# A change to a kernel

A Trainium2 kernel in raw Bass. Each change is traced through the code before it is run; then its result is given, and at the end why.

## The inputs

From the reference program:

~~~python
kernel_name = 'mk_seq_postln_d1_jaxref_r8_e10f01'
~~~

The reference program's inputs, by name, type and shape:

~~~text
L0_attn_x: float32 [8, 512, 128]
L0_attn_Wq: float32 [128, 128]
L0_attn_bq: float32 [128]
L0_attn_Wk: float32 [128, 128]
L0_attn_bk: float32 [128]
L0_attn_Wv: float32 [128, 128]
L0_attn_bv: float32 [128]
L0_attn_Wo: float32 [128, 128]
L0_attn_bo: float32 [128]
L0_attn_phase_modulators: float32 [16, 16]
L0_attn_interference_weights: float32 [16]
L0_ffn_index_b: int32 [256]
L0_ffn_index_t: int32 [256]
L0_ffn_sw1: float32 [64, 128]
L0_ffn_sb1: float32 [64]
L0_ffn_sw2: float32 [64, 128]
L0_ffn_sb2: float32 [64]
L0_ffn_sw3: float32 [128, 64]
L0_ffn_sb3: float32 [128]
L0_ffn_s_ln_g: float32 [64]
L0_ffn_s_ln_b: float32 [64]
L0_ffn_sg_w: float32 [1, 128]
L0_ffn_sg_b: float32 [1]
L0_ffn_eg_w: float32 [8, 128]
L0_ffn_eg_b: float32 [8]
L0_ffn_exp_bias: float32 [8]
L0_ffn_ew1: float32 [8, 64, 128]
L0_ffn_eb1: float32 [8, 64]
L0_ffn_ew2: float32 [8, 64, 128]
L0_ffn_eb2: float32 [8, 64]
L0_ffn_ew3: float32 [8, 128, 64]
L0_ffn_eb3: float32 [8, 128]
L0_ffn_sel_ln_g: float32 [64]
L0_ffn_sel_ln_b: float32 [64]
~~~

## The kernel

This version passes the check below. Parts that the changes do not touch are left out, as marked.

~~~python
from contextlib import ExitStack
import numpy as np
import concourse.bass as bass
from concourse import mybir
ALU = mybir.AluOpType
ACT = mybir.ActivationFunctionType
AX = mybir.AxisListType
F32 = mybir.dt.float32
F32R = mybir.dt.float32r
I32 = mybir.dt.int32
I16 = mybir.dt.int16
BF16 = mybir.dt.bfloat16
P = 128
B, S, E = 8, 512, 128
H, D = 16, 8
W = 16
HID = 64
EXPERTS = 8
M = 256
NB = 4
NG = B // NB
T = S // P
GT = NB * T
NT = B * T
UNITS = NG * H
L = 32
# ... lines 27 to 31 left out
NEWTON_STEPS = 3
SLOTS = 3
# ... lines 34 to 59 stand in the diff
def steps_of(u, usual, last):
    return last if u == UNITS - 1 else usual
# ... lines 62 to 66 left out
A = D + 1
VPAD = (SLOTS - 1) * A
LOOP_TILES, LOOP_CHUNKS = 2, GT // 2
TAIL_TILES, TAIL_CHUNKS = 4, GT // 4
HALF = TAIL_CHUNKS // 2
KERR = 2.7e-18 * 1e6
COS_ONE = 2.0 ** -12 / KERR * 0.99
B_LINKS = 5
# ... lines 75 to 84 stand in the diff
            return ctx.enter_context(nc.sbuf_tensor(name, shape, dt))
        def sem(name):
            return ctx.enter_context(nc.semaphore(name))
        x_group = sb("x_group", [P, NB * S])
        comb = sb("comb", [P, NT, E])
        s_t = sb("s_t", [P, 2, T * NB * S])
        x_rows = s_t[:, 1, 0:NT * E].rearrange("p (j e) -> p j e", e=E)
        probs = sb("probs", [P, 2, T * NB * S])
# ... lines 93 to 99 left out
        v_pad = sb("v_pad", [P, 2, GT, A + 2 * VPAD])
        r_z = sb("r_z", [P, GT * SLOTS])
        x_y = sb("x_y", [P, X_COLS])
        x_p = sb("x_p", [P, X_COLS])
# ... lines 104 to 110 stand in the diff
        w_head = sb("w_head", [P, 2, 3, L])
        b_head = sb("b_head", [P, 2, 3])
        c2 = sb("c2", [P, W, H])
        c2_head = sb("c2_head", [P, 1, W])
        iw = sb("iw", [P, W])
        half_pi = sb("half_pi", [P, 1])
# ... lines 117 to 119 left out
        sw12_t = sb("sw12_t", [P, 2 * HID])
        sw3 = comb[:, NT - 3:NT - 1, :].rearrange("p a (c h) -> p a c h", h=HID)
        sw3_t = sb("sw3_t", [P, 2, P])
        rows = sb("rows", [P, 5, E])
        BO, SB12, SB3, LN_S, LN_X = range(5)
        class Chunk:
# ... lines 126 to 131 left out
            def part(self, t0, k):
                return Chunk(k, [b[:, t0:t0 + k, :] for b in self.buffers])
# ... lines 134 to 143 left out
        x_bo = x_group[:].rearrange("p (k e) -> p k e", e=E)
# ... lines 145 to 150 left out
        MT = M // P
        EC = EXPERTS * HID // P
# ... lines 153 to 158 left out
        tail = new_chunk(GT + 2 * MT, from_tail_memory)
        rest, moe = tail.part(0, GT), tail.part(GT, 2 * MT)
        ew = scratch(3 * EC * P).rearrange("p (i c d) -> p i c d", i=3, c=EC)
        ew_t = scratch((3 * EC + 1) * P).rearrange("p (c d) -> p c d", d=P)
        eb12 = scratch(2 * EXPERTS * HID).rearrange("p (i n) -> p i n", i=2)
        zx = scratch(MT * (EC + 1) * P).rearrange("p (j c n) -> p j c n", j=MT, c=EC + 1)
        G = 1 + EXPERTS
        gate_rows = scratch(P)
        gate_t = scratch(G)
# ... lines 168 to 171 left out
        gates = scratch(MT * G).rearrange("p (j g) -> p j g", j=MT)
        biased = scratch(MT * EXPERTS).rearrange("p (j g) -> p j g", j=MT)
        chosen = scratch(MT * EXPERTS).rearrange("p (j g) -> p j g", j=MT)
# ... lines 175 to 180 stand in the diff
        bound = probs[:, 1, 4 * W * H:]
# ... lines 182 to 193 left out
        psum = ctx.enter_context(nc.psum_tensor("psum", [P, 8, S], F32))
# ... lines 195 to 198 left out
        def products_of(v, wg):
            return psum[:, 7, :] if wg == NWG - 1 else o_ps[(v * (NWG - 1) + wg) % 2]
        names = ("x_loaded x2_loaded sw3_zeroed w_loaded ffw_loaded pm_loaded xg_loaded masks_zeroed b_loaded masks_ready xn_stored "
                 "i_loaded i_ready e_loaded e_zeroed ew_turned ew_ready gathered scattered m_pe m_dve m_act "
                 "x_squared b_step st_shared  r_ready r_max ones_ready w_summed bound_chain flag_ready "
                 "c_free c_staged c_proj c_qkv c_vturned c_v c_scores c_angle c_cos c_max c_exp c_sum c_turned "
# ... lines 205 to 211 stand in the diff
        x_dram = a["L0_attn_x"].rearrange("b (t p) e -> p (b t) e", p=P)
        out_dram = a["out"].rearrange("b (t p) e -> p (b t) e", p=P)
        x1_dram = a["x1"].rearrange("(j p) e -> p j e", p=P)
        def on_all(ap, n):
            return ap.rearrange("(o n) -> o n", o=1).broadcast_to([P, n])
# ... lines 217 to 223 stand in the diff
        class Linked:
            def __init__(self, dve, chain, base):
# ... lines 226 to 231 left out
        C_TILE = W * C_WAVE
        C_UNIT = T * C_TILE
# ... lines 234 to 332 left out
        def _(sp):
# ... lines 334 to 360 left out
                sp.dma_start(loop_chunk.xr, x_dram[:, tile, :]).then_inc(s["xr_loaded"], 16)
                sp.wait_ge(s["x1_ready"], k + 1)
                sp.dma_start(x1_dram[:, tile, :], loop_chunk.x1).then_inc(s["x1_stored"], 16)
                sp.wait_ge(s["y2_ready"], k + 2)
                sp.dma_start(out_dram[:, tile, :], loop_chunk.y).then_inc(s["out_stored"], 16)
            tile = slice(GT - LOOP_TILES, GT)
            sp.dma_start(loop_chunk.xr, x_dram[:, tile, :]).then_inc(s["xr_loaded"], 16)
# ... lines 368 to 374 left out
            sp.dma_start(x1_dram[:, tile, :], loop_chunk.x1).then_inc(s["x1_stored"], 16)
# ... lines 376 to 387 left out
            sp.dma_start(out_dram[:, tile, :], loop_chunk.y).then_inc(s["out_stored"], 16)
            for ready, act_ready, dram, src, stored in (("x1_ready", "x1_act", x1_dram, rest.x1, "x1_stored"),
# ... lines 390 to 394 left out
                sp.dma_start(dram[:, GT + n:NT, :], src[:, n:GT, :]).then_inc(s[stored], 16)
            sp.wait_ge(s["x1_stored"], ALL_STORED)
            sp.wait_ge(s["out_stored"], ALL_STORED)
        @block.gpsimd
        def _(pool):
# ... lines 400 to 405 stand in the diff
                                    pattern=[[-1, P]], channel_multiplier=1).then_inc(s["masks_ready"], 1)
            def stage(n, p, done=s["staged"]):
# ... lines 408 to 412 left out
            def rstd_pool(k, norm):
                ch, n, base = loop_chunk, k * NORMS + norm + 1, (k * NORMS + norm) * 4
# ... lines 415 to 426 left out
                pool.wait_ge(s["rstd_chain"], base + 3)
                nc.gpsimd.tensor_tensor(var, var, t, ALU.add).then_inc(s["rstd_chain"], 1)
                pool.wait_ge(s["rstd_chain"], base + 4)
                nc.gpsimd.tensor_tensor(y, var, minus_half[:], ALU.pow).then_inc(s["rstd_ready"], 1)
            def add_rows(ch, k, loaded):
# ... lines 432 to 444 stand in the diff
            stage(0, 0)
# ... lines 446 to 449 left out
            with pool.If(fast == 1):
                def pair_of_units(g, i, last=False):
                    for half in range(2):
# ... lines 453 to 455 left out
                        if g == 1 and half == 0:
                            k = i - H // 2
                            pool.wait_ge(s["comb_done"], H)
                            pool.wait_ge(s["y2_ready"], k + 1)
                            nc.gpsimd.tensor_copy(comb_chunk, comb[:, bass.ds(k * LOOP_TILES, LOOP_TILES), :]) \
                                .then_inc(s["cs_ready"], 1)
# ... lines 462 to 469 stand in the diff
                with pool.Fori(0, H // 2) as i:
# ... lines 471 to 475 left out
            with pool.Else():
# ... lines 477 to 482 left out
                with pool.Fori(0, LOOP_CHUNKS) as k:
                    pool.wait_ge(s["c_free"], UNITS + 1)
                    pool.wait_ge(s["y2_ready"], k + 1)
                    nc.gpsimd.tensor_copy(comb_chunk, comb[:, bass.ds(k * LOOP_TILES, LOOP_TILES), :]) \
                        .then_inc(s["cs_ready"], 1)
                    add_rows(loop_chunk, k, k * 16 + 16)
                    rstd_pool(k, 0)
# ... lines 490 to 503 stand in the diff
                pool.indirect_dma_start(a["out"].rearrange("b t e -> (b t) e"), bass.IndirectOffsetOnAxis(index[:, 2, j:j + 1], 0),
                                        moe.y[:, j, :], None).then_inc(s["scattered"], 16)
            pool.wait_ge(s["scattered"], 16 * MT)
        @block.scalar
        def _(act):
# ... lines 509 to 531 left out
            scales = [act.alloc_register(f"scale{n}") for n in range(2)]
            with act.If(fast == 1):
                for g in range(NG):
                    with act.Fori(g * H // 2, (g + 1) * H // 2) as i:
                        for p in range(2):
                            u = i * 2 + p
                            act.wait_ge(s["st_copied"], u * T + T)
                            for w in range(WA):
                                act.reg_load(scales[(p + w) % 2], c2[0:1, w, bass.ds(u - g * H, 1)].bitcast(I32))
# ... lines 541 to 546 stand in the diff
                cos_act(act)
                with act.Fori(0, LOOP_CHUNKS) as k:
                    exp_of_h(loop_chunk, k)
            def copy_tile(stage, c, done, n=TAIL_TILES):
                ch, k, t0 = chunk_of(c)
                act.wait_ge(s[f"ff_pe{stage}"], k + 1)
                nc.scalar.activation(ch.tt[:, 0:n, :].rearrange("p k e -> p (k e)"), tail_bank(stage, c)[:, 0:n * E], ACT.Copy) \
                    .then_inc(s[done], 1)
            def scale_tiles(src, dst, chunks, done):
                for c in chunks:
                    for j in range(c * TAIL_TILES, (c + 1) * TAIL_TILES):
                        last = nc.scalar.activation(dst[:, j, :], src[:, j, :], ACT.Identity, bias=tail.shift[:, j, :],
                                                    scale=tail.rstd[:, j, :])
                    last.then_inc(s[done], 1)
# ... lines 561 to 563 left out
            act.wait_ge(s["ln_ready"], 1)
            scale_tiles(tail.y, tail.x1, range(HALF, TAIL_CHUNKS), "x1_act")
            for c in range(HALF, TAIL_CHUNKS):
                copy_tile(3, c, "tt_act")
            for c in range(TAIL_CHUNKS):
# ... lines 569 to 574 stand in the diff
            nc.scalar.activation(moe.e, moe.h[:, :, 0:HID], ACT.Sigmoid).then_inc(s["m_act"], 1)
# ... lines 576 to 627 stand in the diff
                return psum[:, 4:8, :] if first and j % 2 else prep
# ... lines 629 to 694 left out
        def tile_of(bank, j, n=E):
            return bank[:, j * E:j * E + n]
        def ff_pe(pe, stage, ch, k, bank, source=None, ready=None):
            if stage == 1:
                for j in range(ch.k):
                    last = nc.tensor.transpose(tile_of(bank, j), source[:, j, :], ident[:])
                last.then_inc(s["ff_pe1"], 1)
            if stage == 2:
                pe.wait_ge(s["ff_dve1"], k + 1)
                for j in range(ch.k):
                    last = nc.tensor.matmul(tile_of(bank, j), ch.tt[:, j, :], w_o[:], start=True, stop=True)
                last.then_inc(s["ff_pe2"], 1)
            if stage == 3:
                pe.wait_ge(*(ready or (s["x1_ready"], k + 1)))
                for j in range(ch.k):
                    last = nc.tensor.transpose(tile_of(bank, j), ch.x1[:, j, :], ident[:])
                last.then_inc(s["ff_pe3"], 1)
            if stage == 4:
                pe.wait_ge(*(ready or (s["ff_dve3"], k + 1)))
                for j in range(ch.k):
                    last = nc.tensor.matmul(tile_of(bank, j), ch.tt[:, j, :], sw12_t[:], start=True, stop=True)
                last.then_inc(s["ff_pe4"], 1)
            if stage == 6:
                pe.wait_ge(s["ff_dve5"], k + 1)
                for j in range(ch.k // 2):
                    last = nc.tensor.transpose(tile_of(bank, j), ch.u[:, 2 * j:2 * j + 2, :].rearrange("p a h -> p (a h)"),
                                               ident[:])
                last.then_inc(s["ff_pe6"], 1)
            if stage == 7:
                pe.wait_ge(s["ff_dve6"], k + 1)
                for j in range(ch.k):
                    last = nc.tensor.matmul(tile_of(bank, j), ch.tt[:, j // 2, :], sw3_t[:, j % 2, :], start=True, stop=True)
                last.then_inc(s["ff_pe7"], 1)
# ... lines 728 to 732 left out
        def tile_stats(ch, src):
            for j in range(ch.k):
                last = nc.vector.bn_stats(ch.stats[:, j, :], src[:, j, :])
            return last
        def rstd_of(link, ch, n):
            var, y, t = ch.var, ch.rstd, ch.nt
            mean_e, sq_e, mean_o, sq_o = (ch.stats[:, :, i:i + 1] for i in (1, 2, 4, 5))
            nc.vector.tensor_tensor(ch.mean, mean_e, mean_o, ALU.add)
            nc.vector.tensor_tensor(t, mean_e, mean_o, ALU.subtract)
            link(nc.vector.tensor_tensor(var, sq_e, sq_o, ALU.add))
            nc.vector.tensor_scalar(ch.mean, ch.mean, 0.5, None, ALU.mult)
            nc.vector.tensor_scalar(var, var, 1.0 / n, EPS, ALU.mult, ALU.add)
            link(nc.vector.scalar_tensor_tensor(out=y, in0=t, scalar=0.25, in1=t, op0=ALU.mult, op1=ALU.mult))
            link(nc.vector.tensor_tensor(var, var, y, ALU.add))
            link(nc.vector.tensor_scalar(t.bitcast(I32), var.bitcast(I32), 1, None, ALU.logical_shift_right))
            link(nc.vector.tensor_scalar(y.bitcast(I32), t.bitcast(I32), -1.0, RSQRT_MAGIC, ALU.mult, ALU.add))
            for _ in range(NEWTON_STEPS):
                link(nc.vector.scalar_tensor_tensor(out=t, in0=y, scalar=-0.5, in1=y, op0=ALU.mult, op1=ALU.mult))
                link(nc.vector.tensor_tensor(t, t, var, ALU.mult))
                link(nc.vector.scalar_tensor_tensor(out=y, in0=t, scalar=1.5, in1=y, op0=ALU.add, op1=ALU.mult))
        def scaled(ch, src, dst):
            for j in range(ch.k):
                last = nc.vector.tensor_scalar(dst[:, j, :], src[:, j, :], ch.mean[:, j, :], ch.rstd[:, j, :],
                                               ALU.subtract, ALU.mult)
            return last
# ... lines 758 to 760 left out
        def ff_dve(dve, stage, ch, k, bank, link):
# ... lines 762 to 793 left out
                nc.vector.tensor_copy(ch.tt[:, 0:ch.k // 2, :], src[:, 0:ch.k // 2, :]).then_inc(s["ff_dve6"], 1)
            if stage == 7:
                dve.wait_ge(s["ff_pe7"], k + 1)
                dve.wait_ge(s["x1b_ready"], k + 1)
                link(nc.vector.tensor_tensor(ch.xb, src, ch.x1b, ALU.add))
                tile_stats(ch, ch.xb).then_inc(s["stats_ready"], 1)
            if stage == 7.5:
                scaled_by_pool(dve, ch, ch.xb, ch.y, k, 2).then_inc(s["y2_ready"], 1)
# ... lines 802 to 821 stand in the diff
        def experts_weights_dve(dve):
# ... lines 823 to 825 left out
            nc.vector.tensor_copy(gate_t, psum[:, 3, 0:G]).then_inc(s["ew_ready"], 1)
        def experts_weights_pe(pe):
            pe.wait_ge(s["e_loaded"], E_LOADS)
            for i in range(3):
# ... lines 830 to 852 stand in the diff
            for j in range(MT):
                for c in range(EC):
                    nc.tensor.transpose(tile_of(psum[:, 4 + j, :], c), zx[:, j, c, :], ident[:])
                last = nc.tensor.transpose(tile_of(psum[:, 6, :], 1 + j), zx[:, j, EC, :], ident[:])
            last.then_inc(s["m_pe"], 1)
# ... lines 858 to 866 left out
        def wide(ap, n):
            return ap.broadcast_to([P, MT, n])
        def two(bank):
            return bank[:, 0:MT * E].rearrange("p (j e) -> p j e", e=E)
        mask = chosen.rearrange("p j (e o) -> p j e o", o=1).broadcast_to([P, MT, EXPERTS, HID])
        def experts_hidden_dve(dve, link):
# ... lines 873 to 881 stand in the diff
                                               wide(eb12[:, i:i + 1, :], EXPERTS * HID), ALU.add)
            link(last)
            dve.wait_ge(s["m_act"], 1)
            scores = gates[:, :, 1:G]
# ... lines 886 to 903 left out
            nc.vector.tensor_tensor(pair, pair, best.broadcast_to([P, MT, 2]), ALU.subtract).then_inc(s["m_dve"], 1)
# ... lines 905 to 915 stand in the diff
            link(nc.vector.tensor_tensor(pair, pair, best.broadcast_to([P, MT, 2]), ALU.mult))
            dve.wait_ge(s["m_pe"], 4)
            nc.vector.tensor_copy(moe.tt[:, 0, :], psum[:, 6, 0:P])
            nc.vector.tensor_copy(zx_t[:, :, EC, :], psum[:, 6, P:(1 + MT) * P].rearrange("p (j e) -> p j e", e=P))
            for j in range(MT):
                last = nc.vector.tensor_copy(zx_t[:, j, 0:EC, :].rearrange("p c n -> p (c n)"), psum[:, 4 + j, :])
            last.then_inc(s["m_dve"], 1)
# ... lines 923 to 933 left out
        def tail_dve(dve):
            link = Linked(dve, s["chain"], LOOP_CHUNKS * CHUNK_LINKS)
            chunks = [chunk_of(c)[:2] for c in range(TAIL_CHUNKS)]
            def src(stage, c):
                return tail_bank(stage, c).rearrange("p (k e) -> p k e", e=E)
# ... lines 939 to 945 stand in the diff
            link(last)
            link(tile_stats(rest, rest.y))
# ... lines 948 to 958 left out
            for c, (ch, k) in enumerate(chunks):
                dve.wait_ge(s["ff_pe4"], k + 1)
                nc.vector.tensor_tensor(ch.h, src(4, c), rows[:, SB12:SB12 + 1, :].broadcast_to([P, ch.k, E]), ALU.add) \
                    .then_inc(s["ff_dve4"], 1)
                dve.wait_ge(s["ff_dve4"], k + 1)
                last = nc.vector.tensor_tensor(ch.u, ch.h[:, :, 0:HID], ch.h[:, :, HID:E], ALU.mult)
            link(last)
# ... lines 966 to 1004 stand in the diff
                pe.wait_ge(s["x_loaded" if g == 0 else "x2_loaded"], 16)
# ... lines 1006 to 1028 left out
            with pe.If(fast == 1):
# ... lines 1030 to 1037 left out
                for u in range(UNITS):
                    g, p, k = u // H, u % 2, (u - H) // 2
                    def ff_step(m):
                        if g == 1 and m in FF_STEPS:
# ... lines 1042 to 1044 left out
                            if stage in (1, 6):
                                pe.wait_ge(s["st_copied"], min(u + 1, UNITS - 1) * T + T)
                            ff_pe(pe, stage, loop_chunk, k, ff_bank, comb_chunk)
                    for w in range(WA):
                        for v, n in due(u, w, PRODUCT_STEPS, LAST_PRODUCT_STEPS):
                            piece_pe(pe, n, v)
# ... lines 1051 to 1066 stand in the diff
                        if w == 1:
                            ff_step(p * WA + w)
# ... lines 1069 to 1076 left out
            with pe.Else():
                cos_pe(pe)
                with pe.Fori(0, LOOP_CHUNKS) as k:
                    pe.wait_ge(s["cs_ready"], k + 1)
                    for stage in STAGES:
                        ff_pe(pe, stage, loop_chunk, k, ff_bank, comb_chunk)
                experts_weights_pe(pe)
# ... lines 1084 to 1090 stand in the diff
            dve.wait_ge(s["pm_loaded"], 32)
            nc.vector.tensor_scalar(iw[:], iw[:], 1.0 / W, None, ALU.mult)
            nc.vector.tensor_scalar(pm[:, 1, :], pm[:, 0, :], float(1 / (2 * np.pi)), MAGIC, ALU.mult, ALU.add).then_inc(s["c2_step"], 1)
# ... lines 1094 to 1163 left out
            dve.wait_ge(s["ffw_turned"], 1)
            nc.vector.tensor_copy(sw12_t[:], psum[:, 7, 0:P])
            nc.vector.tensor_copy(sw3_t[:].rearrange("p a n -> p (a n)"), psum[:, 7, P:3 * P]).then_inc(s["ffw_ready"], 1)
# ... lines 1167 to 1186 stand in the diff
                    rz = r_z[:, 0:GT * n].rearrange("p (j r) -> p j r", r=n)
# ... lines 1188 to 1214 left out
                for u in range(UNITS):
# ... lines 1216 to 1218 left out
                    for w in range(WA):
# ... lines 1220 to 1227 left out
                        if g == 1 and w == 1 and m in FF_STEPS:
# ... lines 1229 to 1237 stand in the diff
                            ff_dve(dve, FF_STEPS[m], loop_chunk, k, ff_bank, link)
                    if g == 1 and p == 1:
                        assert link.n == CHUNK_LINKS, (link.n, CHUNK_LINKS)
                weigh(UNITS - 1, LAST_TURN_STEPS[WA])
# ... lines 1242 to 1247 stand in the diff
                    for stage in STAGES:
# ... lines 1249 to 1257 left out
def kernel(**inputs):
# ... lines 1259 to 1264 left out
    for name in _INS:
        x = _np.ascontiguousarray(inputs[name])
        arrays[f"in_{name}_dram"] = x
        args[name] = nc.dram_tensor(f"in_{name}_dram", x.shape, _mybir.dt.from_np(x.dtype), kind="ExternalInput").ap()
    args["x1"] = nc.dram_tensor("x1_dram", (4096, 128), _mybir.dt.float32, kind="Internal").ap()
    args["x_next"] = nc.dram_tensor("x_next_dram", (128, 2048), _mybir.dt.float32, kind="Internal").ap()
    args["out"] = nc.dram_tensor("out_0_dram", _OUT, _mybir.dt.float32, kind="ExternalOutput").ap()
# ... lines 1272 to 1274 left out
~~~

## The check

Each version is built for the chip and then run in the instruction-level simulator with its race detector on. The run must end, and the outputs must be finite and agree with the reference within bounds. A version can fail by a data race, a semaphore race, a deadlock, NaN or inf, wrong values, a read of memory that it has not written, or a refusal by the build. The simulator fills memory that was never written with NaN and refuses most reads of bytes that still belong to an earlier tile.

## Change 1, to the kernel above

~~~diff
--- before.py
+++ after.py
@@ -34,26 +34,27 @@
 W_GROUPS = [(0, 3), (3, 3), (6, 3), (9, 3), (12, 3), (15, 1)]
 WA = W - 1
 X_COLS = NB * S
-PIECES = T
+SHARED_B = 2
+ACT_LAST = T * X_COLS - (NB - SHARED_B) * S
+PIECES = T + 1
 LOG2_E = float(np.log2(np.e))
 LOWEST_Y = -126.0
-EXP2_A, EXP2_S, EXP2_Q, EXP2_V, EXP2_D = (1.2068494796143518, 28.58770553111555, 353.9273245574775,
-                                          4.874036037051856, -971.8423292959362)
-PIECE_OPS = 8
+EXP2_A, EXP2_B, EXP2_C, EXP2_D = 5.5933580, 42.364143, 197.45122, 12068.066
+EXP2_ONE = 12068.069
+PIECE_OPS = 7
 PIECE_LINKS = 5
-PIECE_STEPS = {0: (0, 2), 1: (2, 5), 2: (5, 6), 3: (6, 8), 4: (8, 9), 5: (9, 11), 6: (11, 14), 7: (14, 16), 8: (16, 18),
-               9: (18, 21), 10: (21, 22), 11: (22, 23), 12: (23, 26), 13: (26, 29), 14: (29, 32)}
-PRODUCT_STEPS = {5: 0, 9: 1, 13: 2, WA + 1: 3}
+PIECE_STEPS = {0: (0, 3), 1: (3, 5), 2: (5, 6), 3: (6, 8), 4: (8, 10), 5: (10, 12), 6: (12, 15), 7: (15, 18), 8: (18, 19),
+               9: (19, 21), 10: (21, 22), 11: (22, 24), 12: (24, 27), 13: (27, 31), 14: (31, 35)}
+PRODUCT_STEPS = {5: 0, 7: 1, 10: 2, 14: 3, WA + 1: 4}
 COPY_STEPS = {2: 0, 5: 1, 8: 2, 11: 3, 14: 4, WA + 1: 5}
 TURN_STEPS = {4: 0, 7: 1, 10: 2, 13: 3, WA: 4, WA + 2: 5}
-LAST_PIECE_STEPS = {0: (0, 3), 1: (3, 6), 2: (6, 8), 3: (8, 11), 4: (11, 14), 5: (14, 16), 6: (16, 19), 7: (19, 22),
-                    8: (22, 24), 9: (24, 27), 10: (27, 30), 11: (30, 32)}
-LAST_PRODUCT_STEPS = {4: 0, 7: 1, 10: 2, 12: 3}
-LAST_COPY_STEPS = {2: 0, 5: 1, 8: 2, 11: 3, 12: 4, 14: 5}
-LAST_TURN_STEPS = {4: 0, 7: 1, 10: 2, 12: 3, 13: 4, WA: 5}
+LAST_PIECE_STEPS = {0: (0, 3), 1: (3, 5), 2: (5, 7), 3: (7, 10), 4: (10, 12), 5: (12, 15), 6: (15, 18), 7: (18, 20),
+                    8: (20, 23), 9: (23, 26), 10: (26, 28), 11: (28, 31), 12: (31, 35)}
+LAST_PRODUCT_STEPS = {4: 0, 7: 1, 9: 2, 12: 3, 14: 4}
+LAST_COPY_STEPS = {2: 0, 5: 1, 8: 2, 11: 3, 13: 4, 14: 5}
+LAST_TURN_STEPS = {4: 0, 7: 1, 10: 2, 13: 3, 14: 4, WA: 5}
 NWG = len(W_GROUPS)
-GROUP_AT = [0, 1, 2, 3, 4, 5]
-LAST_GROUP_AT = [0, 1, 2, 3, 5, 4]
+GROUP_AT = [0, 1, 2, 3, 5, 4]
 FIRST_OF = {w0: g for g, (w0, n) in enumerate(W_GROUPS)}
 LAST_OF = {w0 + n - 1: g for g, (w0, n) in enumerate(W_GROUPS)}
 SLOT_OF = {w: w - w0 for w0, n in W_GROUPS for w in range(w0, w0 + n)}
@@ -75,10 +76,10 @@
 E_LOADS = 16 * 11
 ALL_STORED = 16 * (1 + LOOP_CHUNKS + 2)
 MOE_DONE = 7
-FF_STEPS = {12: 1, 13: 2, 14: 2.5, 15: 3, 16: 4, 20: 5, 22: 5.5, 25: 5.7, 27: 6, 28: 7, 29: 7.5}
+FF_STEPS = {12: 1, 13: 2, 14: 2.5, 15: 3, 16: 4, 23: 5, 24: 5.5, 25: 5.7, 27: 6, 28: 7, 29: 7.5}
 NORMS = 3
 EXPERTS_STEP = 8
-FF_EXP_STEP = 18
+FF_EXP_STEP = 19
 def postln_kernel(nc, a):
     with ExitStack() as ctx:
         def sb(name, shape, dt=F32):
@@ -104,7 +105,8 @@
         x_next = x_p[:]
         x_2k = sb("x_2k", [P, X_COLS], BF16)
         x_n = x_2k[:].bitcast(I16)
-        c2_last = sb("c2_last", [P, H])
+        c2_last = sb("c2_last", [P, 2, H])
+        ln_one = sb("ln_one", [P, 1])
         ident = sb("ident", [P, P])
         w_qkv = sb("w_qkv", [P, 3, E])
         b_qkv = sb("b_qkv", [P, 3, H])
@@ -175,6 +177,7 @@
         best = scratch(MT).rearrange("p (j o) -> p j o", o=1)
         pair = scratch(MT * 2).rearrange("p (j g) -> p j g", j=MT)
         order = sb("order", [P, EXPERTS])
+        one_row = sb("one_row", [P, P])
         index = sb("index", [P, 3, MT], I32)
         flag = sb("flag", [P, 1], I32)
         x_sq = x_y[:, 0:NT + 1]
@@ -205,7 +208,7 @@
                  "c_copied c_out c_tile c_chain "
                  "c2_step cos_done x_turned x_copied staged proj_done qkv_ready scores_done max_done mrow_done "
                  "qa_ready st_done st_copied exp_done pv_done o_copied ot_done rz_done norm_done sum_done comb_done chain "
-                 "ffw_turned ffw_ready xr_loaded bo_loaded xb_ready cs_ready x1_ready x1_stored y2_ready out_stored "
+                 "ffw_turned ffw_ready xr_loaded bo_loaded bo_added xb_done xb_ready cs_ready x1_ready x1_stored y2_ready out_stored "
                  "ff_pe1 ff_pe2 ff_pe3 ff_pe4 ff_pe6 ff_pe7 ff_dve1 ff_dve3 ff_dve4 ff_dve5 ff_dve6 ff_exp "
                  "x1b_ready stats_ready rstd_chain rstd_ready ln_ready x1_act tt_act piece_ready piece_used piece_chain u_act y2_act").split()
         s = {n: sem(n) for n in names}
@@ -217,7 +220,9 @@
         def chunk_of(c):
             return tail.part(c * TAIL_TILES, TAIL_TILES), LOOP_CHUNKS + c, GT + c * TAIL_TILES
         def tail_bank(stage, c):
-            return psum[:, {1: (0, 1, 2, 3), 2: (4, 5, 6, 7), 3: (0, 1, 2, 3), 4: (4, 5, 6, 7), 6: (0, 1, 2, 3), 7: (7, 0, 1, 2)}[stage][c], :]
+            if stage == 6:
+                return psum[:, c // 2, c % 2 * (S // 2):(c % 2 + 1) * (S // 2)]
+            return psum[:, (0 if stage in (1, 3) else 4) + c, :]
         def one_way(eng):
             eng.wait_ge(s["flag_ready"], 1)
             return eng.value_load(flag[0:1, 0:1], min_val=0, max_val=1)
@@ -400,6 +405,7 @@
             nc.gpsimd.memset(ident[:], 0.0).then_inc(s["masks_zeroed"], 1)
             nc.gpsimd.memset(minus_half[:], -0.5)
             nc.gpsimd.memset(quarter[:], 0.25)
+            nc.gpsimd.memset(one_row[:], 1.0)
             nc.gpsimd.memset(w_head[:], 0.0).then_inc(s["masks_zeroed"], 1)
             pool.wait_ge(s["masks_zeroed"], 2)
             nc.gpsimd.affine_select(out=ident[:], in_=ident[:], compare_op=ALU.not_equal, fill=1.0, base=0,
@@ -432,13 +438,10 @@
                 pool.wait_ge(s["xr_loaded"], loaded)
                 nc.gpsimd.tensor_tensor(ch.xb, ch.xr, rows[:, BO:BO + 1, :].broadcast_to([P, ch.k, E]), ALU.add) \
                     .then_inc(s["xb_ready"], 1)
-            def add_sb3(ch, k, ready=None):
-                pool.wait_ge(*(ready or (s["x1_ready"], k + 1)))
+            def add_sb3(ch, k):
+                pool.wait_ge(s["x1_ready"], k + 1)
                 nc.gpsimd.tensor_tensor(ch.x1b, ch.x1, rows[:, SB3:SB3 + 1, :].broadcast_to([P, ch.k, E]), ALU.add) \
                     .then_inc(s["x1b_ready"], 1)
-            def add_bo():
-                pool.wait_ge(s["bo_loaded"], 16)
-                nc.gpsimd.tensor_tensor(x_bo, x_bo, rows[:, BO:BO + 1, :].broadcast_to([P, GT, E]), ALU.add).then_inc(s["xb_ready"], 1)
             pool.wait_ge(s["w_loaded"], 16 * 3)
             pool.wait_ge(s["b_step"], B_LINKS)
             pool.wait_ge(s["c2_step"], 7)
@@ -462,8 +465,6 @@
                             add_rows(loop_chunk, k, k * 16 + 16)
                             rstd_pool(k, 0)
                             add_sb3(loop_chunk, k)
-                        if last and half:
-                            add_bo()
                         if g == 1 and half == 1:
                             rstd_pool(i - H // 2, 1)
                             rstd_pool(i - H // 2, 2)
@@ -490,14 +491,11 @@
                     add_sb3(loop_chunk, k)
                     rstd_pool(k, 1)
                     rstd_pool(k, 2)
-                add_bo()
             pool.wait_ge(s["i_ready"], 1)
             pool.wait_ge(s["x1_stored"], ALL_STORED)
             for j in range(MT):
                 pool.indirect_dma_start(moe.x1[:, j, :], None, a["x1"], bass.IndirectOffsetOnAxis(index[:, 2, j:j + 1], 0)) \
                     .then_inc(s["gathered"], 16)
-            for c in range(TAIL_CHUNKS):
-                add_sb3(*chunk_of(c)[:2], (s["x1_act"], c - HALF + 1) if c >= HALF else None)
             pool.wait_ge(s["m_dve"], MOE_DONE)
             pool.wait_ge(s["out_stored"], ALL_STORED)
             for j in range(MT):
@@ -541,6 +539,10 @@
                                 if g == 1 and p * WA + w == FF_EXP_STEP:
                                     exp_of_h(loop_chunk, i - H // 2)
                                 act.wait_ge(s["pv_done"], u * WA + (w + 2))
+                                if w == WA - 1:
+                                    nc.scalar.activation(probs[:, (p + w) % 2, 0:ACT_LAST], s_t[:, p, 0:ACT_LAST], ACT.Exp,
+                                                         bias=ln_one[:, 0:1], scale=scales[(p + w) % 2]).then_inc(s["exp_done"], 1)
+                                    continue
                                 nc.scalar.activation(probs[:, (p + w) % 2, :], s_t[:, p, :], ACT.Exp,
                                                      scale=scales[(p + w) % 2]).then_inc(s["exp_done"], 1)
             with act.Else():
@@ -569,6 +571,10 @@
                 ch, k = chunk_of(c)[:2]
                 act.wait_ge(s["ff_dve4"], k + 1)
                 nc.scalar.activation(ch.e, ch.h[:, :, 0:HID], ACT.Sigmoid).then_inc(s["ff_exp"], 1)
+            act.wait_ge(s["ln_ready"], 2)
+            scale_tiles(tail.u, tail.u, range(HALF, TAIL_CHUNKS), "u_act")
+            for c in range(TAIL_CHUNKS):
+                copy_tile(6, c, "ff_dve6", TAIL_TILES // 2)
             act.wait_ge(s["m_dve"], 2)
             nc.scalar.activation(gates, gates, ACT.Sigmoid).then_inc(s["m_act"], 1)
             act.wait_ge(s["m_dve"], 3)
@@ -576,52 +582,51 @@
             act.preload_act_table(ACT.Exp)
             act.wait_ge(s["m_dve"], 4)
             nc.scalar.activation(pair, pair, ACT.Exp).then_inc(s["m_act"], 1)
-            act.wait_ge(s["ln_ready"], 2)
-            scale_tiles(tail.u, tail.u, range(0, HALF), "u_act")
-            for c in range(TAIL_CHUNKS):
-                copy_tile(6, c, "ff_dve6", TAIL_TILES // 2)
             act.wait_ge(s["ln_ready"], 3)
             scale_tiles(tail.xb, tail.y, range(HALF, TAIL_CHUNKS), "y2_act")
         def piece_dve(dve, n, op, u, p, h):
             piece, base = u * PIECES + n, (u * PIECES + n) * PIECE_LINKS
-            scores = s_t[:, p, n * X_COLS:(n + 1) * X_COLS]
-            scale = c2_last[:, h:h + 1]
+            w, start, cols = (W - 1, n * X_COLS, X_COLS) if n < T else (WA - 1, ACT_LAST, T * X_COLS - ACT_LAST)
+            scores = s_t[:, p, start:start + cols]
+            scale = c2_last[:, w - (WA - 1), h:h + 1]
+            at, y, t = x_n[:, 0:cols], x_y[:, 0:cols], x_p[:, 0:cols]
             if op == 0:
                 dve.wait_ge(s["piece_ready"], piece + 1)
-                nc.vector.tensor_scalar(x_n, scores, scale, LOWEST_Y, ALU.mult, ALU.max).then_inc(s["piece_chain"], 1)
+                nc.vector.tensor_scalar(at, scores, scale, LOWEST_Y, ALU.mult, ALU.max).then_inc(s["piece_chain"], 1)
             if op == 1:
                 dve.wait_ge(s["piece_chain"], base + 1)
-                nc.vector.scalar_tensor_tensor(out=x_y[:], in0=scores, scalar=scale, in1=x_n, op0=ALU.mult, op1=ALU.subtract) \
+                nc.vector.scalar_tensor_tensor(out=y, in0=scores, scalar=scale, in1=at, op0=ALU.mult, op1=ALU.subtract) \
                     .then_inc(s["piece_chain"], 1)
             if op == 2:
                 dve.wait_ge(s["piece_chain"], base + 2)
-                nc.vector.tensor_scalar(x_n, x_n, 127.0, 128.0, ALU.add, ALU.mult)
+                nc.vector.tensor_scalar(at, at, 127.0, 128.0, ALU.add, ALU.mult)
             if op == 3:
                 dve.wait_ge(s["piece_used"], piece + 1)
-                nc.vector.scalar_tensor_tensor(out=x_p[:], in0=x_y[:], scalar=EXP2_A, in1=x_y[:], op0=ALU.add, op1=ALU.mult) \
+                nc.vector.scalar_tensor_tensor(out=t, in0=y, scalar=EXP2_A, in1=y, op0=ALU.add, op1=ALU.mult) \
                     .then_inc(s["piece_chain"], 1)
             if op == 4:
                 dve.wait_ge(s["piece_chain"], base + 3)
-                nc.vector.tensor_scalar(x_y[:], x_y[:], EXP2_V, None, ALU.add)
+                nc.vector.scalar_tensor_tensor(out=t, in0=t, scalar=EXP2_B, in1=y, op0=ALU.add, op1=ALU.mult) \
+                    .then_inc(s["piece_chain"], 1)
             if op == 5:
-                nc.vector.scalar_tensor_tensor(out=x_p[:], in0=x_p[:], scalar=EXP2_S, in1=x_p[:], op0=ALU.add, op1=ALU.mult) \
+                dve.wait_ge(s["piece_chain"], base + 4)
+                nc.vector.scalar_tensor_tensor(out=t, in0=t, scalar=EXP2_C, in1=t, op0=ALU.add, op1=ALU.mult) \
                     .then_inc(s["piece_chain"], 1)
             if op == 6:
-                dve.wait_ge(s["piece_chain"], base + 4)
-                nc.vector.scalar_tensor_tensor(out=x_p[:], in0=x_p[:], scalar=EXP2_Q, in1=x_y[:], op0=ALU.add, op1=ALU.mult) \
-                    .then_inc(s["piece_chain"], 1)
-            if op == 7:
                 dve.wait_ge(s["piece_chain"], base + 5)
-                nc.vector.scalar_tensor_tensor(out=x_p[:], in0=x_p[:], scalar=EXP2_D, in1=x_2k[:], op0=ALU.add, op1=ALU.mult) \
+                nc.vector.scalar_tensor_tensor(out=t, in0=t, scalar=EXP2_D, in1=x_2k[:, 0:cols], op0=ALU.add, op1=ALU.mult) \
                     .then_inc(s["piece_ready"], 1)
         def piece_pe(pe, n, u):
             pe.wait_ge(s["piece_ready"], u * PIECES + (n + 2))
             if n == 0:
-                pe.wait_ge(s["o_copied"], u * NWG + 2)
-            for b in range(NB):
-                last = nc.tensor.matmul(products_of(u, NWG - 1)[L * b:L * b + SLOTS * A, :],
-                                        v_pad[:, u % 2, b * T + n, VPAD:VPAD + SLOTS * A],
-                                        x_p[:, b * S:(b + 1) * S], start=(n == 0), stop=(n == PIECES - 1))
+                pe.wait_ge(s["o_copied"], max(u * NWG + 1, 2))
+            wg, kt = (NWG - 1, n) if n < T else (LAST_OF[WA - 1], T - 1)
+            c0 = VPAD if n < T else VPAD - A * SLOT_OF[WA - 1]
+            for b in range(NB) if n < T else range(SHARED_B, NB):
+                at = b * S if n < T else (b - SHARED_B) * S
+                last = nc.tensor.matmul(products_of(u, wg)[L * b:L * b + SLOTS * A, :],
+                                        v_pad[:, u % 2, b * T + kt, c0:c0 + SLOTS * A],
+                                        x_p[:, at:at + S], start=(n == 0), stop=(n == T - 1 or (n == T and u < UNITS - 1)))
             last.then_inc(s["piece_used"], 1)
         def prep_pe(pe, step, n, p, group, first=False):
             def banks(j):
@@ -802,20 +807,51 @@
         CHUNK_LINKS = 1 + 3 + 2 + 1
         STAGES = (1, 2, 2.5, 3, 4, 5, 5.5, 5.7, 6, 7, 7.5)
         def tail_pe(pe):
+            def chunk_stage(stage, c, ready=None):
+                ch, k, t0 = chunk_of(c)
+                ff_pe(pe, stage, ch, k, tail_bank(stage, c), comb[:, t0:t0 + ch.k, :], ready)
             pe.wait_ge(s["comb_done"], UNITS)
             pe.wait_ge(s["y2_ready"], LOOP_CHUNKS + 1)
-            for stage in (1, 2, 3, 4, 6, 7):
-                if stage == 6:
-                    pe.wait_ge(s["ew_ready"], 1)
-                    experts_hidden_pe(pe)
-                if stage == 7:
-                    experts_turn_pe(pe)
-                    pe.wait_ge(s["ff_dve6"], LOOP_CHUNKS + TAIL_CHUNKS)
+            for stage in (1, 2):
                 for c in range(TAIL_CHUNKS):
-                    ch, k, t0 = chunk_of(c)
-                    ready = {3: (s["x1_act"], c - HALF + 1), 4: (s["tt_act"], c - HALF + 1)}[stage] if stage in (3, 4) and c >= HALF else None
-                    ff_pe(pe, stage, ch, k, tail_bank(stage, c), comb[:, t0:t0 + ch.k, :], ready)
+                    chunk_stage(stage, c)
+            for c in range(TAIL_CHUNKS):
+                chunk_stage(3, c, (s["x1_act"], c - HALF + 1) if c >= HALF else None)
+            for c in range(TAIL_CHUNKS):
+                chunk_stage(4, c, (s["tt_act"], c - HALF + 1) if c >= HALF else None)
+            for c in range(TAIL_CHUNKS):
+                chunk_stage(6, c)
+            pe.wait_ge(s["gathered"], 16 * MT)
+            for j in range(MT):
+                last = nc.tensor.transpose(tile_of(psum[:, 3, :], j), moe.x1[:, j, :], ident[:])
+            last.then_inc(s["m_pe"], 1)
+            for c in range(TAIL_CHUNKS):
+                bank, (ch, k, t0) = tail_bank(7, c), chunk_of(c)
+                nc.tensor.matmul(bank.rearrange("p (k e) -> p k e", e=E), one_row[0:1, :],
+                                 rows[0:1, SB3:SB3 + 1, :].broadcast_to([1, TAIL_TILES, E]), start=True, stop=False)
+                pe.wait_ge(s["ff_dve6"], k + 1)
+                for j in range(ch.k):
+                    last = nc.tensor.matmul(tile_of(bank, j), ch.tt[:, j // 2, :], sw3_t[:, j % 2, :], start=False,
+                                            stop=(j == ch.k - 1))
+                last.then_inc(s["ff_pe7"], 1)
+            pe.wait_ge(s["ew_ready"], 1)
+            pe.wait_ge(s["m_dve"], 1)
+            for j in range(MT):
+                nc.tensor.matmul(psum[:, 2, E * MT + j * G:E * MT + (j + 1) * G], moe.tt[:, j, :], gate_t, start=True, stop=True)
+            for j in range(MT):
+                last = nc.tensor.matmul(tile_of(psum[:, 2, :], j), moe.tt[:, j, :], sw12_t[:], start=True, stop=True)
+            last.then_inc(s["m_pe"], 1)
+            for i in range(2):
+                for j in range(MT):
+                    pe.wait_ge(s["xb_done"], 2 * i + j + 1)
+                    last = nc.tensor.matmul(psum[:, 4 + 2 * i + j, :], moe.tt[:, j, :],
+                                            ew_t[:, i * EC:(i + 1) * EC, :].rearrange("p c d -> p (c d)"), start=True, stop=True)
+            last.then_inc(s["m_pe"], 1)
+            experts_turn_pe(pe)
             experts_down_pe(pe)
+        def residual_dve(dve):
+            dve.wait_ge(s["bo_loaded"], 16)
+            nc.vector.tensor_tensor(x_bo, x_bo, rows[:, BO:BO + 1, :].broadcast_to([P, GT, E]), ALU.add).then_inc(s["bo_added"], 1)
         def experts_memory_dve():
             nc.vector.memset(ew_t[:, 3 * EC, :], 0.0).then_inc(s["e_zeroed"], 1)
             nc.vector.memset(zx, 0.0)
@@ -830,23 +866,6 @@
                 for c in range(EC):
                     nc.tensor.transpose(tile_of(psum[:, i, :], c), ew[:, i, c, :], ident[:])
             nc.tensor.transpose(psum[:, 3, 0:G], gate_rows[0:G, :], ident[0:G, 0:G]).then_inc(s["ew_turned"], 1)
-        def experts_hidden_pe(pe):
-            pe.wait_ge(s["gathered"], 16 * MT)
-            for j in range(MT):
-                last = nc.tensor.transpose(tile_of(psum[:, 0, :], j), moe.x1[:, j, :], ident[:])
-            last.then_inc(s["m_pe"], 1)
-            pe.wait_ge(s["m_dve"], 1)
-            for j in range(MT):
-                nc.tensor.matmul(psum[:, 1, j * G:(j + 1) * G], moe.tt[:, j, :], gate_t, start=True, stop=True)
-            for j in range(MT):
-                last = nc.tensor.matmul(tile_of(psum[:, 2, :], j), moe.tt[:, j, :], sw12_t[:], start=True, stop=True)
-            last.then_inc(s["m_pe"], 1)
-            pe.wait_ge(s["ff_dve4"], LOOP_CHUNKS + TAIL_CHUNKS)
-            for i in range(2):
-                for j in range(MT):
-                    last = nc.tensor.matmul(psum[:, 4 + 2 * i + j, :], moe.tt[:, j, :],
-                                            ew_t[:, i * EC:(i + 1) * EC, :].rearrange("p c d -> p (c d)"), start=True, stop=True)
-            last.then_inc(s["m_pe"], 1)
         def experts_turn_pe(pe):
             pe.wait_ge(s["m_dve"], 5)
             nc.tensor.transpose(tile_of(psum[:, 6, :], 0), moe.u[:, 0:MT, :].rearrange("p a h -> p (a h)"), ident[:])
@@ -873,9 +892,10 @@
             def by_expert(ap):
                 return ap.rearrange("p j (e h) -> p j e h", h=HID)
             dve.wait_ge(s["m_pe"], 2)
-            nc.vector.tensor_tensor(gates, psum[:, 1, 0:MT * G].rearrange("p (j g) -> p j g", g=G),
+            nc.vector.tensor_tensor(gates, psum[:, 2, MT * E:MT * (E + G)].rearrange("p (j g) -> p j g", g=G),
                                     wide(gate_b[:, 0:G].rearrange("p (o g) -> p o g", o=1), G), ALU.add).then_inc(s["m_dve"], 1)
             nc.vector.tensor_tensor(moe.h[:, 0:MT, :], two(psum[:, 2, :]), wide(rows[:, SB12:SB12 + 1, :], E), ALU.add)
+            tile_stats(rest, rest.xb)
             dve.wait_ge(s["m_pe"], 3)
             for i in range(2):
                 last = nc.vector.tensor_tensor(hx[:, i, :, :], psum[:, 4 + 2 * i:6 + 2 * i, :],
@@ -905,11 +925,12 @@
             link(nc.vector.tensor_tensor(moe.u, moe.h[:, :, 0:HID], moe.h[:, :, HID:E], ALU.mult))
             dve.wait_ge(s["m_act"], 2)
             link(nc.vector.tensor_tensor(moe.u, moe.u, moe.e, ALU.mult))
-        def experts_down_dve(dve, link):
+        def experts_down_dve(dve, link, rest_out):
             for j in range(MT):
                 nc.vector.tensor_tensor(zx[:, j, 0:EC, :].rearrange("p c (e h) -> p (c e) h", h=HID), mask[:, j, :, :],
                                         moe.u[:, MT + j:MT + j + 1, :].broadcast_to([P, EXPERTS, HID]), ALU.mult)
             nc.vector.tensor_copy(zx[:, :, EC, 0:EXPERTS], chosen).then_inc(s["m_dve"], 1)
+            rest_out()
             dve.wait_ge(s["m_act"], 3)
             link(nc.vector.tensor_reduce(best, pair, AX.X, ALU.add))
             link(nc.vector.reciprocal(best, best))
@@ -939,7 +960,7 @@
             def shifts(ch):
                 nc.vector.scalar_tensor_tensor(out=ch.shift, in0=ch.mean, scalar=-1.0, in1=ch.rstd,
                                                op0=ALU.mult, op1=ALU.mult).then_inc(s["ln_ready"], 1)
-            dve.wait_ge(s["xb_ready"], LOOP_CHUNKS + 1)
+            dve.wait_ge(s["bo_added"], 1)
             for c, (ch, k) in enumerate(chunks):
                 dve.wait_ge(s["ff_pe2"], k + 1)
                 last = nc.vector.tensor_tensor(ch.y, src(2, c), x_bo[:, c * TAIL_TILES:(c + 1) * TAIL_TILES, :], ALU.add)
@@ -966,39 +987,41 @@
             for c in range(TAIL_CHUNKS):
                 last = gated(c)
             link(last)
-            tile_stats(rest, rest.u)
+            link(tile_stats(rest, rest.u))
+            rstd_of(link, rest, HID)
+            shifts(rest)
+            own = tail.part(0, HALF * TAIL_TILES)
+            link(scaled(own, own.u, own.u))
+            dve.wait_ge(s["u_act"], TAIL_CHUNKS - HALF)
+            link(nc.vector.tensor_tensor(rest.u, rest.u, rows[:, LN_S:LN_S + 1, 0:HID].broadcast_to([P, GT, HID]), ALU.mult))
+            nc.vector.tensor_tensor(rest.u, rest.u, rows[:, LN_S:LN_S + 1, HID:E].broadcast_to([P, GT, HID]), ALU.add) \
+                .then_inc(s["ff_dve5"], TAIL_CHUNKS)
             dve.wait_ge(s["m_pe"], 1)
-            nc.vector.tensor_copy(moe.tt[:, 0:MT, :], two(psum[:, 0, :])).then_inc(s["m_dve"], 1)
+            nc.vector.tensor_copy(moe.tt[:, 0:MT, :], two(psum[:, 3, :])).then_inc(s["m_dve"], 1)
+            for c, (ch, k) in enumerate(chunks):
+                dve.wait_ge(s["ff_pe7"], k + 1)
+                dve.wait_ge(*((s["x1_act"], c - HALF + 1) if c >= HALF else (s["x1_ready"], k + 1)))
+                last = nc.vector.tensor_tensor(ch.xb, src(7, c), ch.x1, ALU.add).then_inc(s["xb_done"], 1)
+            dve.wait_ge(s["xb_done"], TAIL_CHUNKS)
             experts_hidden_dve(dve, link)
             link(tile_stats(moe, moe.u))
-            rstd_of(link, tail, HID)
-            shifts(tail)
-            own = tail.part(HALF * TAIL_TILES, GT - HALF * TAIL_TILES + 2 * MT)
-            link(scaled(own, own.u, own.u))
-            dve.wait_ge(s["u_act"], HALF)
-            shared, expert = tail.part(0, GT + MT), tail.part(GT + MT, MT)
-            for at, op, done in ((0, ALU.mult, None), (HID, ALU.add, s["ff_dve5"])):
-                last = nc.vector.tensor_tensor(expert.u, expert.u, wide(rows[:, LN_X:LN_X + 1, at:at + HID], HID), op)
-                last = nc.vector.tensor_tensor(shared.u, shared.u, rows[:, LN_S:LN_S + 1, at:at + HID].broadcast_to([P, GT + MT, HID]), op)
-                if done is None:
-                    link(last)
-                else:
-                    last.then_inc(done, TAIL_CHUNKS)
-                    dve.wait_ge(done, LOOP_CHUNKS + TAIL_CHUNKS)
-            experts_down_dve(dve, link)
-            for c, (ch, k) in enumerate(chunks):
-                dve.wait_ge(s["ff_pe7"], k + 1)
-                dve.wait_ge(s["x1b_ready"], k + 1)
-                nc.vector.tensor_tensor(ch.xb, src(7, c), ch.x1b, ALU.add)
+            rstd_of(link, moe, HID)
+            link(scaled(moe, moe.u, moe.u))
+            shared, expert = moe.part(0, MT), moe.part(MT, MT)
+            for at, op in ((0, ALU.mult), (HID, ALU.add)):
+                nc.vector.tensor_tensor(shared.u, shared.u, wide(rows[:, LN_S:LN_S + 1, at:at + HID], HID), op)
+                link(nc.vector.tensor_tensor(expert.u, expert.u, wide(rows[:, LN_X:LN_X + 1, at:at + HID], HID), op))
+            def rest_out():
+                rstd_of(link, rest, E)
+                shifts(rest)
+                for ch, k in chunks[:HALF]:
+                    scaled(ch, ch.xb, ch.y).then_inc(s["y2_ready"], 1)
+            experts_down_dve(dve, link, rest_out)
             experts_sum_dve(dve, link)
-            done = tail.part(0, GT + MT)
+            done = moe.part(0, MT)
             link(tile_stats(done, done.xb))
             rstd_of(link, done, E)
-            shifts(done)
-            for ch, k in chunks[:HALF]:
-                scaled(ch, ch.xb, ch.y).then_inc(s["y2_ready"], 1)
-            experts = tail.part(GT, MT)
-            scaled(experts, experts.xb, experts.y).then_inc(s["m_dve"], 1)
+            scaled(done, done.xb, done.y).then_inc(s["m_dve"], 1)
         @block.tensor
         def _(pe):
             def turn_x(g):
@@ -1051,16 +1074,16 @@
                         pe.wait_ge(s["exp_done"], u * WA + (w + 1))
                         if w in FIRST_OF:
                             wg = FIRST_OF[w]
-                            pe.wait_ge(s["o_copied"], max(u * NWG + (wg + 1 if wg >= 2 else wg), 2))
+                            pe.wait_ge(s["o_copied"], max(u * NWG + (wg + 1 if wg >= 2 else 2 * wg), 2))
                         c0 = VPAD - A * SLOT_OF[w]
                         for kt in range(T):
-                            for b in range(NB):
+                            for b in range(SHARED_B if w == WA - 1 and kt == T - 1 else NB):
                                 at = (kt * NB + b) * S
                                 last = nc.tensor.matmul(
                                     products_of(u, wg)[L * b:L * b + SLOTS * A, :], v_pad[:, p, b * T + kt, c0:c0 + SLOTS * A],
                                     probs[:, (p + w) % 2, at:at + S],
                                     start=(kt == 0 and w in FIRST_OF),
-                                    stop=(kt == T - 1 and w in LAST_OF))
+                                    stop=(w in LAST_OF and kt == (T - 2 if u == UNITS - 1 and w == WA - 1 and b >= SHARED_B else T - 1)))
                         last.then_inc(s["pv_done"], 1)
                         for v, at in due(u, w, TURN_STEPS, LAST_TURN_STEPS):
                             turn_products(v, at)
@@ -1084,7 +1107,8 @@
                 tail_pe(pe)
         @block.vector
         def _(dve):
-            nc.vector.memset(half_pi[:], float(np.pi / 2)).then_inc(s["piece_ready"], 1)
+            nc.vector.memset(half_pi[:], float(np.pi / 2))
+            nc.vector.memset(ln_one[:], float(np.log(EXP2_ONE))).then_inc(s["piece_ready"], 1)
             nc.vector.memset(comb[:, NT - 3:NT - 1, :], 0.0).then_inc(s["sw3_zeroed"], 1)
             nc.vector.memset(m_pad[:], 0.0).then_inc(s["xg_loaded"], 16)
             nc.vector.memset(ones, 1.0)
@@ -1167,20 +1191,22 @@
             dve.wait_ge(s["ffw_ready"], 1)
             nc.vector.memset(psum[:, 7, :], 0.0).then_inc(s["o_copied"], 2)
             dve.wait_ge(s["c2_step"], 7)
-            nc.vector.tensor_scalar(c2_last[:], c2[:, W - 1, :], LOG2_E, None, ALU.mult).then_inc(s["piece_used"], 1)
+            nc.vector.tensor_scalar(c2_last[:], c2[:, WA - 1:W, :], LOG2_E, None, ALU.mult).then_inc(s["piece_used"], 1)
             dve.wait_ge(s["st_shared"], T // 2)
             dve.wait_ge(s["piece_used"], 1)
             fast = one_way(dve)
             with dve.If(fast == 1):
                 def copy_products(v, at):
-                    wg = steps_of(v, GROUP_AT, LAST_GROUP_AT)[at]
+                    wg = GROUP_AT[at]
                     if wg == NWG - 1:
-                        dve.wait_ge(s["piece_used"], v * PIECES + (PIECES + 1))
+                        dve.wait_ge(s["piece_used"], v * PIECES + (T + 1))
                     else:
                         dve.wait_ge(s["pv_done"], v * WA + (sum(W_GROUPS[wg]) + 3))
+                        if wg == LAST_OF[WA - 1]:
+                            dve.wait_ge(s["piece_used"], v * PIECES + (PIECES + 1))
                     nc.vector.tensor_copy(o_sb[:, at % 2, :], products_of(v, wg)).then_inc(s["o_copied"], 1)
                 def weigh(v, at):
-                    w0, n = W_GROUPS[steps_of(v, GROUP_AT, LAST_GROUP_AT)[at]]
+                    w0, n = W_GROUPS[GROUP_AT[at]]
                     n1 = v * NWG + (at + 1)
                     dve.wait_ge(s["ot_done"], n1)
                     ot = ot_ps[:, :, 0:n * A].rearrange("p j (r e) -> p j r e", e=A)
@@ -1229,9 +1255,11 @@
                             ff_dve(dve, FF_STEPS[m], loop_chunk, k, ff_bank, link)
                         if u + 1 < UNITS:
                             prep_dve(dve, w, u + 1, 1 - p)
-                        elif w == 1:
+                        elif w == 5:
                             dve.wait_ge(s["exp_done"], u * WA)
                             experts_memory_dve()
+                        elif w == 7:
+                            residual_dve(dve)
                         elif w == EXPERTS_STEP:
                             experts_weights_dve(dve)
                         if g == 1 and w != 1 and m in FF_STEPS:
@@ -1242,6 +1270,7 @@
                 tail_dve(dve)
             with dve.Else():
                 experts_memory_dve()
+                residual_dve(dve)
                 cos_dve(dve)
                 with dve.Fori(0, LOOP_CHUNKS) as k:
                     link = Linked(dve, s["chain"], k * CHUNK_LINKS)
~~~

### Trace

1. Hunks in diff order.
 - Constants: PIECES 4→5, ACT_LAST = 8192−1024 = 7168, new EXP2 coefficients, new step tables, one GROUP_AT.
 - FF_STEPS: stages 5 and 5.5 move to 23 and 24; FF_EXP_STEP becomes 19.
 - SBUF: c2_last [P,2,H], ln_one [P,1], one_row [P,P].
 - Semaphores: bo_added, xb_done.
 - tail_bank: stage 6 puts chunks 0,1 in bank 0 and chunks 2,3 in bank 1, half a bank each; stage 7 uses banks 4 to 7.
 - Pool: one_row memset; add_bo and the tail add_sb3 removed.
 - ACT: w=14 writes 7168 columns with bias ln_one; tail order changed.
 - piece_dve/piece_pe: fifth piece, 7 operations.
 - tail_pe, experts_hidden, tail_dve and experts_down reordered; residual_dve added.
 - PV loop: o_copied wait, shortened last kt, new stop.
 - DVE start and c2_last; last-unit schedule.

2. Piece arithmetic. Do five links still match? `piece_chain` increments come from ops 0, 1, 3, 4 and 5, which is PIECE_LINKS = 5. Op 6 increments piece_ready. The waits are base+1 (op 1), +2 (op 2), +3 (op 4), +4 (op 5) and +5 (op 6), each on its producer. Op 2 overwrites x_n after op 1 has read it. The polynomial at y=0 gives 12068.066. Its slope is B·C = 42.364·197.451 = 8365, and D·ln 2 = 8365. Its square term is B²+A·C = 2899, and D·ln²2/2 = 2899. This is exp2 times 12068.

3. Are the w=14 rows scaled consistently? ACT adds ln(12068.069) for the first 7168 columns. The rest, at kt=3 and b=2,3, starts at 6144+1024 = 7168 and comes from piece 4 with the same factor. Numerator and ones column share the factor, so it cancels.

4. Piece counts. piece_used starts at 1 (c2_last), and piece_ready starts at 1 (ln_one memset). Piece 4 of unit v brings piece_used to 5v+6, which is `v * PIECES + (PIECES + 1)`. Bank 7 needs pieces 0 to 3, 5v+5, which is `v * PIECES + (T + 1)`. Both agree.

5. PSUM reuse in the unit loop. o_copied starts at 2, and copy `at` of unit u gives 6u+at+3.
 - Group 0 reuses group 3 of u−1, count 6u; the wait is 6u.
 - Group 1 reuses group 4 of u−1 (at=5), count 6u+2; the wait is 2·wg = 2 above 6u.
 - Groups 2, 3 and 4 need 6u+3, 6u+4 and 6u+5, as waited.
 - Bank 7 needs 6u+1 (at=4), as waited.
 All are covered.

6. Does piece 4 accumulate into a live group? In a usual unit it is issued at step 16, w=1 of the next unit. Group 0 of that unit, (5u+5)%2, uses the other bank, and group 1 starts at w=3. In unit 31 it is issued at w=14 before that step's matmuls and after the start at w=12. There its stop is False, and b≥2 stops at kt=T−2, issued later. In usual units piece 4 itself stops b≥2. The quadrants 32b are separate.

7. Schedule deadlock? Usual unit: piece 4's op 3 is index 31, at w=14. It needs piece 3 used, which PE does at w=14, fed by index 27 at w=13. Piece 1's index 10 at w=5 needs piece 0 on PE at w=5, and that piece finished at w=3. Last unit: index 17 at w=6 needs piece 1 on PE at w=7, ready from w=5. PE's step w=6 needs o_copied 6u+3, from the copy at w=2, besides ScalarE's `exp_done`. The printed lines show no cycle.

8. ln_one and half_pi. half_pi loses its increment, but ln_one follows it on VectorE and carries it. The Trainium skill gives VectorE a strict FIFO queue. ACT's w=14 runs long after pieces have passed through PE and pv_done.

9. residual_dve at w=7 of unit 31 waits bo_loaded. The SP lines that load x_bo are left out. Earlier, add_bo stood in Pool before `rstd_pool(i - H // 2, 1)` of the last half, so the load did not hang on the final y2_ready. In the Else path the wait now precedes the chunk loop. Whether the load comes before SP's loop is not printed.

10. New operands. one_row[0:1,:] against a broadcast rows[0:1] is a K=1 matmul with 512 outputs in one bank. start=True clears the bank, and the four tile matmuls then add with start=False. one_row is written by Pool before the second `masks_zeroed`, and ident's `masks_ready` follows that.

11. Tail banks.
 - Banks 0 and 1 at stage 6: stage 3's reads there ended before stage 4, by ff_dve3.
 - Bank 3 for the gathered transposes: `tt_act` was awaited for c=3.
 - Banks 4 to 7 at stage 7: ff_dve5 follows the stage 4 reads.
 - Hidden matmuls: each bank 4+2i+j waits `xb_done` 2i+j+1.
 - Bank 2 for gates and shared: one m_pe follows both.
 These close.

12. Is stage 6 safe with two chunks in one bank? PE runs `for c in range(TAIL_CHUNKS): chunk_stage(6, c)`. Each call waits `ff_dve5 ≥ k+1`, but the DVE add gives `.then_inc(s["ff_dve5"], TAIL_CHUNKS)`, so all four waits open together. Chunk 0 writes bank 0, columns 0 to 255, and raises ff_pe6 to k+1. PE then writes chunk 1 into bank 0, columns 256 to 511, with no wait on ACT. ACT's `copy_tile(6, c, "ff_dve6", ...)` waits only `ff_pe6 ≥ k+1` and reads bank 0, columns 0 to 255, all 128 partitions. PE's next wait on ff_dve6 comes only in stage 7.

13. Could something still separate them? ACT has already finished `scale_tiles(tail.u, ...)`, because DVE awaited u_act before ff_dve5. ACT is therefore free when ff_pe6 rises, while PE is transposing chunk 1. No semaphore orders the ACT read of chunk 0 against the PE write of chunk 1. The Trainium skill's PSUM page makes a TensorE write and a ScalarE read in one bank and quadrant a collision even at disjoint columns; it guards by bank, not address. Chunks 2 and 3 repeat this in bank 1. The former stage 6 gave each chunk its own bank.

14. Remaining tail counts. ln_ready is 1 (y), 2 (rest.u), 3 (rest.xb in rest_out), matching ACT's waits. m_dve 5 is the zx copy that experts_turn_pe awaits. rest_out gives y2_ready HALF increments, and the last scaling ends m_dve. u_act needs TAIL_CHUNKS−HALF = 2, which ACT gives. None of these stalls.

15. Weighing. The piece pipeline, bank rotation and tail counts hold. The Else path wait on bo_loaded is undecided from printed lines and lies on the slow path. The unguarded sharing of banks 0 and 1 between PE's stage 6 transposes and ACT's copies is unordered on every schedule, though its columns are disjoint, so it shows only if conflicts are judged by bank. The check lists that conflict among data races. The forecast is a PSUM bank conflict, with real doubt left for a pass.

Verdict before the run: it fails with a data race (chance of passing: 45 in 100).

### Result

The version failed with a data race.

~~~text
PsumBankConflict: PSUM bank conflict (core 0): Activation READ(psum) and the earlier PE WRITE(psum) both use PSUM bank 0, partitions 0-31, and nothing orders them: the earlier instruction is PE instruction #10829 and engine Activation is only synchronized with PE instructions through #10827.
Prior Instruction I-14064 :  PE Matmult out=[dt.float32@psum_set+384:[[4096, 128], [1, 128]]] in=[dt.float32@ident_set:[[128, 128], [1, 128]], dt.float32@probs_set+13184:[[16384, 128], [1, 128]]] start_tensor_calc=True stop_tensor_calc=True is_transpose=True tile_size=(128, 128) tile_position=(0, 0)  update:S[ff_pe6]++1
Current Instruction I-1508 : ACT Activation wait:S[ff_pe6]>=9 out=[dt.float32@probs_set+5120:[[16384, 128], [1, 256]]] in=[dt.float32@psum_set:[[4096, 128], [1, 256]], 0, 1, 0] func=ActivationFunctionType.Copy  update:S[ff_dve6]++1
~~~

## Trying a fix

Steps 12 and 13 found it. I-1508, released by `S[ff_pe6]>=9`, is chunk 0's copy, synchronized through PE #10827; I-14064, #10829 at offset 384, is chunk 1's second transpose. Each even chunk's copy must wait for its odd partner's increment too: 10 and 12.

~~~diff
--- before.py
+++ after.py
@@ -552,5 +552,5 @@
             def copy_tile(stage, c, done, n=TAIL_TILES):
                 ch, k, t0 = chunk_of(c)
-                act.wait_ge(s[f"ff_pe{stage}"], k + 1)
+                act.wait_ge(s[f"ff_pe{stage}"], k + 2 - c % 2 if stage == 6 else k + 1)
                 nc.scalar.activation(ch.tt[:, 0:n, :].rearrange("p k e -> p (k e)"), tail_bank(stage, c)[:, 0:n * E], ACT.Copy) \
                     .then_inc(s[done], 1)
~~~

The copies of chunks 0 and 1 now wait for `ff_pe6` at 10, those of chunks 2 and 3 for 12, so both writers of a bank precede its readers. PE issues all four stage 6 chunks without waiting on `ff_dve6`, so no cycle arises. Stage 3 keeps its counts. The remaining risk is a fault later in the reordered tail, which the stopped run may have hidden. Chance of passing: 77 in 100.

The patched version passed the check.

The run confirms that the awaited pair removes the conflict in bank 0, and it met none in bank 1; the patched version was not run on a chip. This cures the fault: ACT now reads each shared bank after both chunks' transposes. It gives up overlap of an even chunk's copy with its partner's transposes, and keeps the packing. A PE wait on `ff_dve6` before each odd chunk would also order them.

## Why change 1 failed

The deciding rule is in the Trainium skill's PSUM page: a TensorE write and a ScalarE read in one bank and quadrant need an order even at disjoint columns. Before the change `tail_bank` gave each stage 6 chunk a bank of its own, 0 to 3, so a wait for that chunk's own transposes was enough.

By the skill page a chip that overlaps the two accesses raises `PSUM_COLLISION` and may return wrong data to the reader; this was not run on a chip.

The trace in hindsight. The forecast was right, and steps 12 and 13 decided it. The message shows the conflict in bank 0; the failing run stopped there, so the repeat in bank 1 was not seen. One sentence of step 15 goes too far: the printed check names a data race but lists no PSUM bank conflict under it; the result shows that it counts as one. Step 9 left the bo_loaded order open on left-out SP lines; those hunks stay unchanged and the patched version passed, so the path the check ran does not stall there. If that was the fast path, the Else path is still untested. Step 15's doubt whether conflicts are judged by bank is settled: they are.

To carry over. When a change packs several chunks' PE outputs into one PSUM bank, check that every PE write to that bank is ordered against each access by another engine to the same 32-partition quadrant of it, whatever the columns: for a read, either it waits for all those writes, or the next write waits for the read.
